# A change to a kernel

A Trainium2 kernel in raw Bass. Each change is traced through the code before it is run; then its result is given, and at the end why.

## The kernel

This version passes the check below. Parts that the changes do not touch are left out, as marked.

~~~python
from contextlib import ExitStack
import concourse.bass as bass
from concourse import mybir
P = 128
ALU = mybir.AluOpType
ACT = mybir.ActivationFunctionType
F32 = mybir.dt.float32
F16 = mybir.dt.float16
BF16 = mybir.dt.bfloat16
I32 = mybir.dt.int32
U32 = mybir.dt.uint32
AX = mybir.AxisListType
def hyena_ffn_kernel(nc, x, W_in, b_in, k0, k1, gamma, beta, W_out, b_out, w_gate, w_up, w_down, out):
    T, D = x.shape[1], x.shape[2]
    K = k0.shape[2]
    H = w_gate.shape[0]
    NB = T // P
    KD = D // P
    HB = H // P
    CG = 16
    CH = CG // 2
# ... lines 22 to 28 stand in the diff
    CHUNK = 512
    TPC = CHUNK // P
    NCHUNK = T // CHUNK
    STEPS = NCHUNK * HB
    SG = STEPS // NG
    PAIRS = 3 * HB // 2
    W = 2 * K
    PER_V = D * 2 * W
# ... lines 37 to 41 left out
    KTOP = 2.0 ** 8
# ... lines 43 to 47 left out
    taps_seq = nc.dram_tensor("taps_seq", [2 * PER_V + K], F16, kind="Internal").ap()
    with ExitStack() as ctx:
        def sb(name, shape, dt=F32):
            return ctx.enter_context(nc.sbuf_tensor(name, shape, dt))
        def sem(name):
            return ctx.enter_context(nc.semaphore(name))
        def bank(name):
            return ctx.enter_context(nc.psum_tensor(name, [P, 512], F32))
        res = sb("res", [P, NB, D])
        xT = sb("xT", [P, 4, T], F16)
        x1y2 = sb("x1y2", [P, D, NB])
# ... lines 59 to 61 left out
        wq = sb("wq", [P, 2, KD, 3 * D], F16)
# ... lines 63 to 69 left out
        bias = sb("bias", [P, 3 * D])
        bout = sb("bout", [P, D])
        ident32 = sb("ident32", [P, P])
        stats = sb("stats", [P, 8, 6])
        mv = sb("mv", [P, NB, 2])
        lns = sb("lns", [P, 8, NB])
        minus_half = sb("minus_half", [P, 8])
        gb = sb("gb", [P, 2, KD])
        gnorm = sb("gnorm", [P, 4, KD])
        ones = sb("ones", [P, P])
        pmw = sb("pmw", [P, P])
        dgm = sb("dgm", [P, P])
        kmax = sb("kmax", [P, 2, KD, 2])
# ... lines 83 to 87 left out
        r1, r2, r1p, nmr, ls0, r2r = (lns[:, i, :] for i in range(6))
        y1f = ybuf[:, 0:2 * D].rearrange("p (c b) -> p c b", b=NB)
        y1hl = ybuf[:, 2 * D:4 * D].bitcast(F16).rearrange("p (e c b) -> p e c b", e=2, b=NB)
        xn = ybuf[:, :].rearrange("p (r d) -> p r d", d=D)
# ... lines 92 to 101 left out
        win = borrow("b0", band_flat[0], KD * 3 * D).rearrange("p (k n) -> p k n", k=KD)
        wgm = borrow("b0", band_flat[0], KD * 3 * D).rearrange("p (k n) -> p k n", k=KD)
        tsq = borrow("b0", band_flat[0], 3 * D)
        gu_int = borrow("b1", band_flat[1], 2 * HB * D).bitcast(I32).rearrange("p (u d) -> p u d", d=D)
        kin = borrow("b1", band_flat[1], KD * 2 * K).rearrange("p (h v t) -> p h v t", h=KD, v=2)
        wsq = borrow("x0", vx_flat[0], KD * 3 * D // 2).bitcast(BF16).rearrange("p (k n) -> p k n", k=KD)
        bbc = borrow("x0", vx_flat[0], KD * P).rearrange("p (k n) -> p k n", k=KD)
        kpd = sgh[:, :, :].rearrange("p a t -> p (a t)").bitcast(F16).rearrange("p (h v e w) -> p h v e w", h=KD, v=2, e=2)
        wd_int = borrow("x1", vx_flat[1], KD * H).bitcast(I32).rearrange("p (a h) -> p a h", a=KD)
        unit_f = borrow("x1", vx_flat[1], 2 * D).rearrange("p (r d) -> p r d", r=2)
        bin_row = borrow("h0", vhl_flat[0], 3 * D)
        scl = borrow("h1", vhl_flat[1], 3 * D)
# ... lines 114 to 121 left out
        bank_c = [bank(f"bank_c{i}") for i in range(2)]
# ... lines 123 to 128 left out
        x_loaded = [sem(f"x_loaded{i}") for i in range(NBATCH)]
        win_loaded, gb_loaded, bin_loaded, bout_loaded = sem("win_loaded"), sem("gb_loaded"), sem("bin_loaded"), sem("bout_loaded")
        k_loaded, wout_loaded, int_loaded = sem("k_loaded"), sem("wout_loaded"), sem("int_loaded")
        consts_ready = sem("consts_ready")
        dve_chain, pool_chain = sem("dve_chain"), sem("pool_chain")
# ... lines 134 to 146 stand in the diff
        proj_mm, proj_ev, vx_ready, vh_ready, vl_ready = (
            sem("proj_mm"), sem("proj_ev"), sem("vx_ready"), sem("vh_ready"), sem("vl_ready"))
        res_ready, bout_added = sem("res_ready"), sem("bout_added")
        band_loaded = [[sem(f"band_loaded{v}{h}") for h in range(2)] for v in range(2)]
        conv_mm = [sem(f"conv_mm{i}") for i in range(2)]
        lo_copied, c_added, y1_ready, y1h_ready, y1l_ready, y2_ready, ymax_ready = (
            sem("lo_copied"), sem("c_added"), sem("y1_ready"), sem("y1h_ready"), sem("y1l_ready"), sem("y2_ready"), sem("ymax_ready"))
        gate_mm, up_mm, sg_ready, h_ready, hh_ready, hl_ready, down_mm, folded = (
            sem("gate_mm"), sem("up_mm"), sem("sg_ready"), sem("h_ready"), sem("hh_ready"), sem("hl_ready"),
            sem("down_mm"), sem("folded"))
        wo_max, wo_tp, wo_rm, wo_all, wo_ready = sem("wo_max"), sem("wo_tp"), sem("wo_rm"), sem("wo_all"), sem("wo_ready")
        st_ready, ysc_ready, y_tp, yh_ready, yl_ready, out_mm, out_ready = (
            sem("st_ready"), sem("ysc_ready"), sem("y_tp"), sem("yh_ready"), sem("yl_ready"), sem("out_mm"), sem("out_ready"))
        out_stored = sem("out_stored")
# ... lines 161 to 165 left out
        def col(ap, i):
            return ap[:, i:i + 1]
# ... lines 168 to 172 left out
        def pair_dst(q, e):
            if q < HB:
                return wgu[:, e, :, 2 * q * P:2 * (q + 1) * P]
            j = q - HB
            return wd[:, e, 2 * j:2 * j + 2, :]
        def batch_of(b):
            return max(m for m in range(NBATCH) if CUTS[m] <= b)
        def banks_of(G):
            return None if G >= NG - 2 else NPB * (G // 2 + 1) + 2 * (G % 2)
# ... lines 182 to 197 stand in the diff
            for h in range(KD):
                for v in range(2):
                    dst = bass.AP(taps_seq.tensor, taps_seq.offset + v * PER_V + h * P * 2 * W, [[2 * W, P], [1, 2 * W]])
                    sp.dma_start(dst, kpd[:, h, v, :, :].rearrange("p e w -> p (e w)")).then_inc(kpad_stored, 16)
            tail = bass.AP(taps_seq.tensor, taps_seq.offset + 2 * PER_V, [[K, 1], [1, K]])
            sp.dma_start(tail, kpd[0:1, 0, 0, 0, 0:K]).then_inc(kpad_stored, 16)
            sp.wait_ge(kpad_stored, 16 * 5)
            for G in range(NG):
# ... lines 206 to 212 stand in the diff
                            sp.wait_ge(conv_mm[v], 2 * (G - 1) + h + 1)
                        src = bass.AP(taps_seq.tensor, taps_seq.offset + v * PER_V + (G * CG + h * CH) * 2 * W, [[1, P], [1, CH * 2 * W]])
                        sp.dma_start(bands[:, v, h * CH:(h + 1) * CH, :, :].rearrange("p c e w -> p (c e w)"), src).then_inc(band_loaded[v][h], 16)
            SB = 4
            for i in range(NB // SB):
                sp.wait_ge(out_ready, SB * i + SB)
                sp.dma_start(out_v[:, SB * i:SB * (i + 1), :], res[:, SB * i:SB * (i + 1), :]).then_inc(out_stored, 16)
            sp.wait_ge(out_stored, 16 * (NB // SB))
        @block.tensor
        def _(pe):
# ... lines 223 to 225 left out
            pe.wait_ge(wsq_ready, 2)
            for i in range(2):
                for k in range(KD):
# ... lines 229 to 248 stand in the diff
                    for k in range(KD):
                        last = mm(o, xr[:, b % 4, 2 * e + k, :], wq[:, f, k, D:2 * D], n == 0, n == 5)
                        n += 1
                last.then_inc(x1_mm, 1)
            def project(n, b):
                r = n // NPB
# ... lines 255 to 262 left out
            def transpose_pair(q):
                pe.wait_ge(unit_ready, q + 1)
                if q > 0:
                    pe.wait_ge(unit_l, q)
                for k in range(2):
                    for r in range(2):
                        last = nc.tensor.transpose(w_bank[:, (2 * k + r) * P:(2 * k + r + 1) * P], unit_f[:, r, k * P:(k + 1) * P], ident32[:, :])
                last.then_inc(unit_tp, 1)
            def beta_weights():
                pe.wait_ge(bbc_ready, 1)
                for i in range(2):
                    for k in range(KD):
                        last = mm(bank_p[i][:, 0:half], bbc[:, k, :], win[:, k, i * half:(i + 1) * half], k == 0, k == KD - 1)
                last.then_inc(beta_mm, 1)
            def scale_columns():
                pe.wait_ge(scl_ready, 1)
                for i in range(6):
                    last = mm(w_bank[:, i:i + 1], scl[:, i * P:(i + 1) * P], ident32[:, 0:1], True, True)
                last.then_inc(sdg_mm, 1)
# ... lines 282 to 302 stand in the diff
                    if p % PB == 0 and p // PB >= 2:
                        pe.wait_ge(proj_ev, p // PB - 1)
# ... lines 305 to 312 stand in the diff
                terms = [(0, 0), (1, 0)] + ([(0, 1)] if general else [])
                if i < 8:
                    o, u, free, done = ((bank_g, h, sg_ready, gate_mm), (bank_u, HB + h, h_ready, up_mm))[i // 4]
# ... lines 316 to 326 left out
            def down_part(n, i, general):
                h = n % HB
                if i == 0:
                    pe.wait_ge(hh_ready, n + 1)
                    pe.wait_ge(hl_ready, n + 1)
                    if h == 0 and n > 0:
                        pe.wait_ge(folded, 2 * (n // HB))
# ... lines 334 to 362 left out
            def conv_channel(G, v, i):
                r, g = divmod(G, 2)
                if i % CH == 0:
                    pe.wait_ge(band_loaded[v][i // CH], 16 * (G + 1))
                if v == 0 and i == 0:
                    if g == 0:
# ... lines 369 to 375 stand in the diff
                half_unit = 4 * G + 2 * v + i // CH
                if i % CH == 0 and half_unit >= 2:
                    pe.wait_ge(c_added, half_unit - 1)
                src = vhl[:, r % 2, :, g * CG + i, :] if v == 0 else y1hl[:, :, i, :]
                o = bank_c[i // CH][:, (i % CH) * 2 * NB:(i % CH + 1) * 2 * NB].rearrange("p (e b) -> p e b", e=2)
# ... lines 381 to 388 left out
            def find_wo_max():
                pe.wait_ge(proj_ev, NPB * NR - 1)
                pe.wait_ge(wo_max, 1)
                nc.tensor.transpose(bank_p[0][:, 0:P], pmw[:, :], ident32[:, :]).then_inc(wo_tp, 1)
            def spread_wo_max():
# ... lines 394 to 403 stand in the diff
                    if G == 0:
                        ffn_step(0, general)
# ... lines 406 to 408 left out
                    if G == NG - 2:
                        spread_wo_max()
                    project_beside(banks_of(G), SG * G + 1, general)
                    if G < NG - 1:
                        convolve_beside(G, 1, SG * G + 2, general)
                    else:
                        convolve(G, 1)
                        ffn_step(SG * G + 2, general)
# ... lines 417 to 425 stand in the diff
                body(True)
            with pe.Else():
# ... lines 428 to 450 left out
            pe.wait_ge(y2_ready, 2 * NG)
            for b in range(NB + 2):
                if b < NB:
                    transpose_y(b)
                if b >= 2:
                    project_out(b - 2)
# ... lines 457 to 463 stand in the diff
            ):
                act.dma_start(dst, src).then_inc(s, 16)
            act.wait_ge(consts_ready, 1)
            nc.scalar.activation(cst[:, 20:21], minus_half[:, 0:1], ACT.Silu)
            act.wait_ge(gnorm_ready, 1)
            act.wait_ge(win_loaded, 16)
            for k in range(KD):
                nc.scalar.activation(wsq[:, k, :], win[:, k, :], ACT.Square, scale=gnorm[:, 0, k:k + 1]).then_inc(wsq_ready, 1)
            def normalise(b):
                if b in CUTS:
# ... lines 474 to 480 stand in the diff
                               x_bank[b % 3][:, 0:D].rearrange("p (k t) -> p k t", k=KD)).then_inc(xh_ready, 1)
            def reverse_x(b):
                act.wait_ge(xl_ready, b + 1)
# ... lines 484 to 489 stand in the diff
                nc.scalar.copy(vhl[:, r % 2, 0, :, PB * m:PB * (m + 1)], vx[:, r % 2, 0, :, PB * m:PB * (m + 1)]).then_inc(vh_ready, 1)
            def round_pair(q):
                act.wait_ge(unit_tp, q + 1)
# ... lines 493 to 513 stand in the diff
                    act.wait_ge(hl_ready, n - 1)
                nc.scalar.activation(sgh[:, n % 2, :], bank_g[:, :], ACT.Silu, scale=c(C_GS)).then_inc(sg_ready, 1)
# ... lines 516 to 526 left out
            def round_y1(G):
# ... lines 528 to 530 left out
                nc.scalar.activation(y1hl[:, 0, :, :], y1f[:, :, :], ACT.Copy, scale=Y1_SCALE).then_inc(y1h_ready, 1)
            act.wait_ge(ffn_consts, 1)
# ... lines 533 to 553 left out
            def scale_y(b):
                if b >= 4:
                    act.wait_ge(y_tp, b - 3)
                nc.scalar.activation(ysc[:, b % 4, :], x1y2[:, :, b:b + 1].rearrange("p c o -> p (c o)"), ACT.Copy,
                                     scale=col(st[:, 0, :], b)).then_inc(ysc_ready, 1)
# ... lines 559 to 571 left out
        def _(dve):
            chain = [0]
            def link(ins):
                chain[0] += 1
                ins.then_inc(dve_chain, 1)
                dve.wait_ge(dve_chain, chain[0])
            def power_of_two(dst, src, scale):
                link(nc.vector.tensor_scalar(dst, src, TINY, None, ALU.max))
# ... lines 580 to 609 stand in the diff
                blocks = slice(PB * m, PB * (m + 1))
                r2b = bass.AP(r2.tensor, r2.offset + PB * m, [r2.ap[0], [0, 2 * CR], [1, PB]])
                nc.vector.tensor_tensor(vx[:, r % 2, :, :, blocks].rearrange("p i c b -> p (i c) b"),
                                        bank_p[n % 2][:, :].rearrange("p (b c) -> p c b", b=PB), r2b, ALU.mult).then_inc(proj_ev, 1)
            def split_pair(q):
                dve.wait_ge(unit_h, q + 1)
                nc.vector.tensor_tensor(pair_dst(q, 1), w_bank[:, :].rearrange("p (k t) -> p k t", k=2), pair_dst(q, 0),
                                        ALU.subtract).then_inc(unit_l, 1)
            def column_scales():
                dve.wait_ge(norm_mm, 1)
                for i in range(2):
                    cols = slice(i * half, (i + 1) * half)
                    last = nc.vector.scalar_tensor_tensor(out=tsq[:, cols], in0=bank_c[i][:, 0:half], scalar=4.0 * D,
                                                          in1=tsq[:, cols], op0=ALU.mult, op1=ALU.add)
                link(last)
# ... lines 625 to 637 stand in the diff
                    cols = slice(i * half, (i + 1) * half)
                    last = nc.vector.tensor_tensor(bin_row[:, cols], bank_p[i][:, 0:half], bin_row[:, cols], ALU.add)
                last.then_inc(bin_ready, 1)
            def ffn_constants():
# ... lines 642 to 650 left out
                link(power_of_two(c(C_HS), c(C_T), TOP))
                link(nc.vector.reciprocal(c(C_FS), c(C_HS)))
                link(nc.vector.tensor_tensor(c(C_FS), c(C_FS), c(C_REC + 1), ALU.mult))
                link(nc.vector.tensor_tensor(c(C_FS), c(C_FS), c(C_REC + 2), ALU.mult))
# ... lines 655 to 661 stand in the diff
            link(nc.vector.tensor_tensor(gnorm[:, 3, :], gnorm[:, 0, :], gnorm[:, 1, :], ALU.max))
            nc.vector.scalar_tensor_tensor(out=gnorm[:, 0, :], in0=gnorm[:, 2, :], scalar=0.5, in1=gnorm[:, 3, :],
                                           op0=ALU.mult, op1=ALU.add).then_inc(gnorm_ready, 1)
            dve.wait_ge(consts_ready, 1)
# ... lines 666 to 708 stand in the diff
                nc.vector.scalar_tensor_tensor(out=sgh[:, n % 2, :], in0=bank_u[:, :], scalar=c(C_HS), in1=sgh[:, n % 2, :],
                                               op0=ALU.mult, op1=ALU.mult).then_inc(h_ready, 1)
            def split_h(n):
                dve.wait_ge(hh_ready, n + 1)
                nc.vector.tensor_tensor(hhl[:, n % 3, 1, :], sgh[:, n % 2, :], hhl[:, n % 3, 0, :], ALU.subtract).then_inc(hl_ready, 1)
            def fold(chunk):
                dve.wait_ge(down_mm, HB * (chunk + 1))
                dve.wait_ge(bout_added, TPC * (chunk + 1))
                for a in range(2):
                    tiles = res[:, TPC * chunk + 2 * a:TPC * chunk + 2 * a + 2, :].rearrange("p b d -> p (b d)")
                    nc.vector.scalar_tensor_tensor(out=tiles, in0=bank_d[a][:, :], scalar=c(C_FS), in1=tiles,
                                                   op0=ALU.mult, op1=ALU.add).then_inc(folded, 1)
            def add_halves(G, v, h):
# ... lines 722 to 725 left out
                nc.vector.tensor_tensor(y1f[:, h * CH:(h + 1) * CH, :], o[:, 0, :, :], conv_lo[:, h, :, :], ALU.add).then_inc(c_added, 1)
# ... lines 727 to 734 left out
            def output_weights():
# ... lines 736 to 745 left out
                nc.vector.tensor_reduce(pmw[:, 0:1], wout[:, :, :].rearrange("p k n -> p (k n)"), AX.X, ALU.max,
                                        apply_absolute_value=True).then_inc(wo_max, 1)
# ... lines 748 to 816 left out
        def _(pool):
            chain = [0]
            def link(ins):
                chain[0] += 1
                ins.then_inc(pool_chain, 1)
                pool.wait_ge(pool_chain, chain[0])
# ... lines 823 to 831 left out
                                         pattern=[[1, P]], channel_multiplier=1))
            nc.gpsimd.memset(kpd[:, :, :, :, :].rearrange("p h v e w -> p (h v e w)").bitcast(F32), 0.0).then_inc(consts_ready, 1)
# ... lines 834 to 849 stand in the diff
                tile = vx[:, r % 2, :, :, PB * m:PB * (m + 1)]
                row = bias[:, :]
                off = bass.AP(row.tensor, row.offset + r * CR, [row.ap[0], [2 * D, 2], [1, CR], [0, PB]])
                nc.gpsimd.tensor_tensor(tile, tile, off, ALU.add).then_inc(vx_ready, 1)
            def split_v(n):
                r, m = divmod(n, NPB)
                blocks = slice(PB * m, PB * (m + 1))
                pool.wait_ge(vh_ready, n + 1)
                nc.gpsimd.tensor_tensor(vhl[:, r % 2, 1, :, blocks], vx[:, r % 2, 0, :, blocks], vhl[:, r % 2, 0, :, blocks],
                                        ALU.subtract).then_inc(vl_ready, 1)
            def pair(q):
                src, s = pair_src(q)
# ... lines 862 to 910 stand in the diff
                r, g = divmod(G, 2)
                pool.wait_ge(c_added, 4 * G + 2 + h + 1)
                nc.gpsimd.tensor_tensor(x1y2[:, G * CG + h * CH:G * CG + (h + 1) * CH, :], y1f[:, h * CH:(h + 1) * CH, :],
                                        vx[:, r % 2, 1, g * CG + h * CH:g * CG + (h + 1) * CH, :], ALU.mult).then_inc(y2_ready, 1)
            for G in range(NG):
# ... lines 916 to 920 left out
                if banks_of(G) is not None:
                    add_bias(banks_of(G))
                    split_v(banks_of(G))
                    add_bias(banks_of(G) + 1)
# ... lines 925 to 930 stand in the diff
    import numpy as np
    import concourse.bacc as bacc
# ... lines 933 to 943 left out
~~~

## The check

Each version is built for the chip and then run in the instruction-level simulator with its race detector on. The run must end, and the outputs must be finite and agree with the reference within bounds. A version can fail by a data race, a semaphore race, a deadlock, NaN or inf, wrong values, a read of memory that it has not written, or a refusal by the build. The simulator fills memory that was never written with NaN and refuses most reads of bytes that still belong to an earlier tile.

## Change 1, to the kernel above

~~~diff
--- before.py
+++ after.py
@@ -22,7 +22,11 @@
     NG = D // CG
     CR = 32
     NR = D // CR
-    CUTS = (0, 4, 12, 20, 28, NB)
+    CUTS = (0, 4, 8, 16, 24, NB)
+    LAG = 8
+    NA = 20
+    JA = 6
+    PAIR0 = 20
     NBATCH = len(CUTS) - 1
     PB = 8
     NPB = NB // PB
@@ -134,13 +138,14 @@
         gnorm_ready, wsq_ready, norm_mm = sem("gnorm_ready"), sem("wsq_ready"), sem("norm_mm")
         bbc_ready, beta_mm, bin_ready = sem("bbc_ready"), sem("beta_mm"), sem("bin_ready")
         scl_ready, wgs_ready, wqh_ready, wql_ready, bias_ready = (
-            sem("scl_ready"), sem("wgs_ready"), sem("wqh_ready"), sem("wql_ready"), sem("bias_ready"))
+            sem("scl_ready"), [sem(f"wgs_ready{k}") for k in range(2)], sem("wqh_ready"), [sem(f"wql_ready{k}") for k in range(2)],
+            sem("bias_ready"))
         kscale_ready, kpad_ready, kpad_stored = sem("kscale_ready"), sem("kpad_ready"), sem("kpad_stored")
         sdg_mm, sdg_ready = sem("sdg_mm"), sem("sdg_ready")
         stats_ready, r_ready, r2_ready, r2r_ready = sem("stats_ready"), sem("r_ready"), sem("r2_ready"), sem("r2r_ready")
-        xn_ready, x_tp, xh_ready, xl_ready, xr_ready = (
-            sem("xn_ready"), sem("x_tp"), sem("xh_ready"), sem("xl_ready"), sem("xr_ready"))
-        x1_mm, x1_ready = sem("x1_mm"), sem("x1_ready")
+        xna_ready, xnp_ready, x_tp, xh_ready, xl_ready, xr_ready = (
+            sem("xna_ready"), sem("xnp_ready"), sem("x_tp"), sem("xh_ready"), sem("xl_ready"), sem("xr_ready"))
+        x1_mm, x1a_ready, x1v_ready, x1_biased = sem("x1_mm"), sem("x1a_ready"), sem("x1v_ready"), sem("x1_biased")
         pm_ready, pm_tp, rm_ready, max_mm = sem("pm_ready"), sem("pm_tp"), sem("rm_ready"), sem("max_mm")
         ffn_consts = sem("ffn_consts")
         unit_ready, unit_tp, unit_h, unit_l = sem("unit_ready"), sem("unit_tp"), sem("unit_h"), sem("unit_l")
@@ -182,16 +187,21 @@
         block = ctx.enter_context(nc.Block())
         @block.sync
         def _(sp):
-            for m in range(NBATCH):
+            def load_x(m):
                 s = slice(CUTS[m], CUTS[m + 1])
                 sp.dma_start(res[:, s, :], x_v[:, s, :]).then_inc(x_loaded[m], 16)
-                if m == 1:
-                    for h in range(KD):
-                        sp.dma_start(kin[:, h, 0, :], k0[0, h * P:(h + 1) * P, :]).then_inc(k_loaded, 16)
-                        sp.dma_start(kin[:, h, 1, :], k1[0, h * P:(h + 1) * P, :]).then_inc(k_loaded, 16)
+            load_x(0)
+            sp.dma_start(win[:, :, :], W_in.rearrange("(k p) n -> p k n", p=P)).then_inc(win_loaded, 16)
+            load_x(1)
+            load_x(2)
+            for h in range(KD):
+                sp.dma_start(kin[:, h, 0, :], k0[0, h * P:(h + 1) * P, :]).then_inc(k_loaded, 16)
+                sp.dma_start(kin[:, h, 1, :], k1[0, h * P:(h + 1) * P, :]).then_inc(k_loaded, 16)
             sp.dma_start(gu_int[:, 0:HB, :], w_gate.rearrange("(u p) d -> p u d", p=P)).then_inc(int_loaded, 16)
+            load_x(3)
             sp.dma_start(gu_int[:, HB:2 * HB, :], w_up.rearrange("(u p) d -> p u d", p=P)).then_inc(int_loaded, 16)
             sp.dma_start(wd_int[:, :, :], w_down.rearrange("(a p) h -> p a h", p=P)).then_inc(int_loaded, 16)
+            load_x(4)
             sp.dma_start(bout[:, :], bass.AP(b_out.tensor, b_out.offset, [[0, P], [1, D]])).then_inc(bout_loaded, 16)
             sp.dma_start(wout[:, :, :], W_out.rearrange("(k p) n -> p k n", p=P)).then_inc(wout_loaded, 16)
             sp.wait_ge(kpad_ready, 2)
@@ -206,7 +216,8 @@
                 for v in range(2):
                     for h in range(2):
                         if G == 0 and v == 0:
-                            sp.wait_ge(wql_ready, 2)
+                            for k in range(KD):
+                                sp.wait_ge(wql_ready[k], 1)
                         elif G == 0:
                             sp.wait_ge(unit_ready, HB)
                         else:
@@ -229,20 +240,28 @@
                     last = mm(bank_c[i][:, 0:half], ones16, wsq[:, k, i * half:(i + 1) * half], k == 0, k == KD - 1)
             last.then_inc(norm_mm, 1)
             def transpose_x(b):
-                pe.wait_ge(xn_ready, b + 1)
+                if b < NA:
+                    pe.wait_ge(xna_ready, b + 1)
+                else:
+                    pe.wait_ge(xnp_ready, b - NA + 1)
                 if b >= 3:
                     pe.wait_ge(xl_ready, b - 2)
-                if b in CUTS:
-                    s = slice(b, CUTS[batch_of(b) + 1])
-                    pe.wait_ge(r2_ready, batch_of(b) + 1)
+                if b - 2 in CUTS:
+                    s = slice(b - 2, CUTS[batch_of(b - 2) + 1])
+                    pe.wait_ge(r2_ready, batch_of(b - 2) + 1)
                     mm(x_bank[b % 3][:, D:D + s.stop - s.start], flip, r2[:, s], True, True)
                 for k in range(KD):
                     last = nc.tensor.transpose(x_bank[b % 3][:, k * P:(k + 1) * P], xn[:, b % 4, k * P:(k + 1) * P], ident32[:, :])
                 last.then_inc(x_tp, 1)
+            def x1_evicted(j):
+                if j < JA:
+                    pe.wait_ge(x1a_ready, j + 1)
+                else:
+                    pe.wait_ge(x1v_ready, j - JA + 1)
             def project_x1(b):
                 pe.wait_ge(xr_ready, b + 1)
                 if b >= 4 and b % 2 == 0:
-                    pe.wait_ge(x1_ready, b - 2)
+                    x1_evicted(b // 2 - 2)
                 o = bank_c[(b // 2) % 2][:, (b % 2) * D:(b % 2 + 1) * D]
                 n = 0
                 for e, f in ((0, 0), (1, 0), (0, 1)):
@@ -282,21 +301,20 @@
             def first_stage(b):
                 if b < NB:
                     transpose_x(b)
-                if b == 2:
-                    beta_weights()
-                if b == 3:
+                if b == 5:
                     scale_columns()
-                if b == 4:
+                if b == LAG:
                     pe.wait_ge(wqh_ready, 2)
-                    pe.wait_ge(wql_ready, 2)
-                if b == 11:
+                    for k in range(KD):
+                        pe.wait_ge(wql_ready[k], 1)
+                if b == 15:
                     pe.wait_ge(pm_ready, 1)
                     nc.tensor.transpose(w_bank[:, 0:P], pmw[:, :], ident32[:, :]).then_inc(pm_tp, 1)
-                if b == 13:
+                if b == 17:
                     pe.wait_ge(rm_ready, 1)
                     mm(w_bank[:, 0:4], ones[:, :], dgm[:, 0:4], True, True).then_inc(max_mm, 1)
-                p = b - 4
-                if p >= 0:
+                p = b - LAG
+                if 0 <= p < NB:
                     project_x1(p)
                     if p == 0:
                         pe.wait_ge(bin_ready, 1)
@@ -305,8 +323,8 @@
                     last = project(p // PB, p)
                     if p % PB == PB - 1:
                         last.then_inc(proj_mm, 1)
-                if b >= 16 and b % 2 == 0 and (b - 16) // 2 < PAIRS:
-                    transpose_pair((b - 16) // 2)
+                if b > PAIR0 and (b - PAIR0) % 2 == 1 and (b - PAIR0) // 2 < PAIRS:
+                    transpose_pair((b - PAIR0) // 2)
             def ffn_part(n, i, general):
                 h = n % HB
                 tok = slice(n // HB * CHUNK, (n // HB + 1) * CHUNK)
@@ -369,7 +387,8 @@
                         pe.wait_ge(vh_ready, NPB * (r + 1))
                         pe.wait_ge(vl_ready, NPB * (r + 1))
                     if G == 0:
-                        pe.wait_ge(x1_ready, NB)
+                        x1_evicted(NB // 2 - 2)
+                        x1_evicted(NB // 2 - 1)
                 if v == 1 and i == 0:
                     pe.wait_ge(y1h_ready, G + 1)
                     pe.wait_ge(y1l_ready, G + 1)
@@ -394,10 +413,6 @@
                 pe.wait_ge(wo_rm, 1)
                 mm(bank_p[0][:, 0:4], ones[:, :], dgm[:, 0:4], True, True).then_inc(wo_all, 1)
             def body(general):
-                for b in range(FORK, NB + 4):
-                    first_stage(b)
-                pe.wait_ge(unit_h, PAIRS)
-                pe.wait_ge(unit_l, PAIRS)
                 for G in range(NG):
                     if G == NG - 2:
                         find_wo_max()
@@ -417,9 +432,11 @@
                 for n in (STEPS - 2, STEPS - 1):
                     for i in range(8):
                         down_part(n, i, general)
-            FORK = 17
-            for b in range(FORK):
+            beta_weights()
+            for b in range(NB + LAG):
                 first_stage(b)
+            pe.wait_ge(unit_h, PAIRS)
+            pe.wait_ge(unit_l, PAIRS)
             pe.wait_ge(ffn_consts, 1)
             general = pe.value_load(flag[0:1, 0:1], min_val=0, max_val=1)
             with pe.If(general > 0):
@@ -457,7 +474,6 @@
         @block.scalar
         def _(act):
             for dst, src, s in (
-                (win[:, :, :], W_in.rearrange("(k p) n -> p k n", p=P), win_loaded),
                 *((gb[:, i, k:k + 1], a[k * P:(k + 1) * P].rearrange("(p o) -> p o", o=1), gb_loaded)
                   for i, a in enumerate((gamma, beta)) for k in range(KD)),
                 (bin_row[:, :], bass.AP(b_in.tensor, b_in.offset, [[0, P], [1, 3 * D]]), bin_loaded),
@@ -474,7 +490,7 @@
                     act.wait_ge(r_ready, batch_of(b) + 1)
                 if b >= 4:
                     act.wait_ge(x_tp, b - 3)
-                nc.scalar.activation(xn[:, b % 4, :], res[:, b, :], ACT.Identity, bias=col(nmr, b), scale=col(r1, b)).then_inc(xn_ready, 1)
+                nc.scalar.activation(xn[:, b % 4, :], res[:, b, :], ACT.Identity, bias=col(nmr, b), scale=col(r1, b)).then_inc(xna_ready, 1)
             def round_x(b):
                 act.wait_ge(x_tp, b + 1)
                 nc.scalar.copy(xT[:, 0:KD, b * P:(b + 1) * P],
@@ -484,6 +500,14 @@
                 if b >= 4:
                     act.wait_ge(x1_mm, b - 3)
                 nc.scalar.copy(xr[:, b % 4, :, ::-1], xT[:, :, b * P:(b + 1) * P]).then_inc(xr_ready, 1)
+            def evict_x1(j):
+                act.wait_ge(x1_mm, 2 * j + 2)
+                for b in (2 * j, 2 * j + 1):
+                    if b in CUTS:
+                        act.wait_ge(r2r_ready, batch_of(b) + 1)
+                    o = bank_c[j % 2][:, (b % 2) * D:(b % 2 + 1) * D]
+                    last = nc.scalar.activation(x1y2[:, :, b:b + 1].rearrange("p c o -> p (c o)"), o, ACT.Copy, scale=col(r2r, b))
+                last.then_inc(x1a_ready, 1)
             def round_v(n):
                 r, m = divmod(n, NPB)
                 act.wait_ge(vx_ready, n + 1)
@@ -493,21 +517,23 @@
                 nc.scalar.copy(pair_dst(q, 0), w_bank[:, :].rearrange("p (k t) -> p k t", k=2)).then_inc(unit_h, 1)
             normalise(0)
             normalise(1)
-            for b in range(NB + 6):
-                if b + 2 < NB:
+            for b in range(NB + LAG + 5):
+                if b + 2 < NA:
                     normalise(b + 2)
                 if b < NB:
                     round_x(b)
                 if b == 2:
                     for k in range(KD):
-                        act.wait_ge(wgs_ready, k + 1)
+                        act.wait_ge(wgs_ready[k], 1)
                         nc.scalar.copy(wq[:, 0, k, :], wgm[:, k, :]).then_inc(wqh_ready, 1)
-                if 0 <= b - 2 < NB:
-                    reverse_x(b - 2)
-                if b >= 17 and b % 2 == 1 and (b - 17) // 2 < PAIRS:
-                    round_pair((b - 17) // 2)
-                if b >= 13 and (b - 13) % PB == 0:
-                    round_v((b - 13) // PB)
+                if 0 <= b - LAG + 2 < NB:
+                    reverse_x(b - LAG + 2)
+                if b >= LAG + 2 and (b - LAG) % 2 == 0 and (b - LAG) // 2 - 1 < JA:
+                    evict_x1((b - LAG) // 2 - 1)
+                if b > PAIR0 and (b - PAIR0) % 2 == 1 and (b - PAIR0) // 2 < PAIRS:
+                    round_pair((b - PAIR0) // 2)
+                if b >= LAG + 10 and (b - LAG - 10) % PB == 0 and (b - LAG - 10) // PB < NPB:
+                    round_v((b - LAG - 10) // PB)
             def silu(n):
                 act.wait_ge(gate_mm, n + 1)
                 if n >= 2:
@@ -580,30 +606,32 @@
                 link(nc.vector.reciprocal(dst, dst))
                 link(nc.vector.tensor_scalar(dst.bitcast(U32), dst.bitcast(U32), EXPONENT, None, ALU.bitwise_and))
                 return nc.vector.tensor_scalar(dst, dst, scale, None, ALU.mult)
-            def layernorm_stats(m):
-                dve.wait_ge(x_loaded[m], 16)
-                for b in range(CUTS[m], CUTS[m + 1]):
-                    last = nc.vector.bn_stats(stats[:, b - CUTS[m], :], res[:, b, :])
-                link(last)
-                for b in range(CUTS[m], CUTS[m + 1]):
-                    last = nc.vector.bn_aggr(mv[:, b, :], stats[:, b - CUTS[m], :])
-                last.then_inc(stats_ready, 1)
+            def layernorm_stats(first, last):
+                for b in range(first, last):
+                    if b in CUTS:
+                        dve.wait_ge(x_loaded[batch_of(b)], 16)
+                    ins = nc.vector.bn_stats(stats[:, b % 8, :], res[:, b, :])
+                link(ins)
+                for b in range(first, last):
+                    ins = nc.vector.bn_aggr(mv[:, b, :], stats[:, b % 8, :])
+                if last in CUTS:
+                    ins.then_inc(stats_ready, 1)
             def split_x(b):
                 dve.wait_ge(xh_ready, b + 1)
-                if b in CUTS:
-                    s = slice(b, CUTS[batch_of(b) + 1])
+                if b - 2 in CUTS:
+                    s = slice(b - 2, CUTS[batch_of(b - 2) + 1])
                     nc.vector.tensor_copy(r2r[:, s], x_bank[b % 3][:, D:D + s.stop - s.start]).then_inc(r2r_ready, 1)
                 nc.vector.tensor_tensor(xT[:, KD:2 * KD, b * P:(b + 1) * P], x_bank[b % 3][:, 0:D].rearrange("p (k t) -> p k t", k=KD),
                                         xT[:, 0:KD, b * P:(b + 1) * P], ALU.subtract).then_inc(xl_ready, 1)
-            def evict_x1(b):
-                dve.wait_ge(x1_mm, b + 1 if b % 2 else b + 2)
-                if b == 0:
-                    dve.wait_ge(bias_ready, 1)
-                if b in CUTS:
-                    dve.wait_ge(r2r_ready, batch_of(b) + 1)
-                o = bank_c[(b // 2) % 2][:, (b % 2) * D:(b % 2 + 1) * D]
-                nc.vector.scalar_tensor_tensor(out=x1y2[:, :, b:b + 1].rearrange("p c o -> p (c o)"), in0=o, scalar=col(r2r, b),
-                                               in1=bias[:, D:2 * D], op0=ALU.mult, op1=ALU.add).then_inc(x1_ready, 1)
+            def evict_x1(j):
+                dve.wait_ge(x1_mm, 2 * j + 2)
+                for b in (2 * j, 2 * j + 1):
+                    if b in CUTS:
+                        dve.wait_ge(r2r_ready, batch_of(b) + 1)
+                pair = slice(2 * j, 2 * j + 2)
+                scales = bass.AP(r2r.tensor, r2r.offset + 2 * j, [r2r.ap[0], [0, D], [1, 2]])
+                nc.vector.tensor_tensor(x1y2[:, :, pair], bank_c[j % 2][:, :].rearrange("p (b c) -> p c b", b=2), scales,
+                                        ALU.mult).then_inc(x1v_ready, 1)
             def scale_bank(n):
                 r, m = divmod(n, NPB)
                 dve.wait_ge(proj_mm, n + 1)
@@ -625,13 +653,11 @@
                 link(nc.vector.tensor_scalar(scl.bitcast(I32), tsq.bitcast(I32), 1, EXPONENT, ALU.logical_shift_right, ALU.bitwise_and))
                 nc.vector.tensor_scalar(scl.bitcast(I32), scl.bitcast(I32), -1.0, float(205 << 23), ALU.mult, ALU.add).then_inc(scl_ready, 1)
                 dve.wait_ge(scl_ready, 1)
-                for k in range(KD):
-                    nc.vector.scalar_tensor_tensor(out=wgm[:, k, :], in0=win[:, k, :], scalar=gb[:, 0, k:k + 1], in1=scl,
-                                                   op0=ALU.mult, op1=ALU.mult).then_inc(wgs_ready, 1)
+                nc.vector.scalar_tensor_tensor(out=wgm[:, 0, :], in0=win[:, 0, :], scalar=gb[:, 0, 0:1], in1=scl,
+                                               op0=ALU.mult, op1=ALU.mult).then_inc(wgs_ready[0], 1)
             def split_input_weights():
-                for k in range(KD):
-                    dve.wait_ge(wqh_ready, k + 1)
-                    nc.vector.tensor_tensor(wq[:, 1, k, :], wgm[:, k, :], wq[:, 0, k, :], ALU.subtract).then_inc(wql_ready, 1)
+                dve.wait_ge(wqh_ready, 1)
+                nc.vector.tensor_tensor(wq[:, 1, 0, :], wgm[:, 0, :], wq[:, 0, 0, :], ALU.subtract).then_inc(wql_ready[0], 1)
             def input_bias():
                 dve.wait_ge(beta_mm, 1)
                 for i in range(2):
@@ -655,7 +681,7 @@
                 link(nc.vector.tensor_scalar(c(C_FS), c(C_FS), 1.0 / 127.0 / 127.0, None, ALU.mult))
                 link(nc.vector.tensor_reduce(c(C_T), c(C_MAX, 3), AX.X, ALU.max))
                 nc.vector.tensor_scalar(flag[:, :], c(C_T), EXACT, None, ALU.is_gt).then_inc(ffn_consts, 1)
-            layernorm_stats(0)
+            layernorm_stats(0, 4)
             dve.wait_ge(gb_loaded, 16 * 2 * KD)
             link(nc.vector.scalar_tensor_tensor(out=gnorm[:, 0:2, :], in0=gb[:, :, :], scalar=-1.0, in1=gb[:, :, :], op0=ALU.mult, op1=ALU.max))
             nc.vector.tensor_tensor(gnorm[:, 2, :], gnorm[:, 0, :], gnorm[:, 1, :], ALU.min)
@@ -666,43 +692,51 @@
             for k in range(KD):
                 last = nc.vector.tensor_scalar(bbc[:, k, :], ones[:, :], gb[:, 1, k:k + 1], None, ALU.mult)
             last.then_inc(bbc_ready, 1)
-            layernorm_stats(1)
             dve.wait_ge(bin_loaded, 16)
             link(nc.vector.scalar_tensor_tensor(out=tsq, in0=bin_row, scalar=2.0, in1=bin_row, op0=ALU.mult, op1=ALU.mult))
-            column_scales()
-            dve.wait_ge(k_loaded, 64)
-            link(nc.vector.tensor_reduce(kmax[:, 0, :, :], kin[:, :, :, :], AX.X, ALU.max, apply_absolute_value=True))
-            power_of_two(kmax[:, 1, :, :].rearrange("p h v -> p (h v)"), kmax[:, 0, :, :].rearrange("p h v -> p (h v)"), KTOP).then_inc(kscale_ready, 1)
-            for b in range(1, NB + 7):
-                if b in (3, 10, 13):
-                    layernorm_stats({3: 2, 10: 3, 13: 4}[b])
+            for b in range(1, NB + LAG + 5):
+                if b == 1:
+                    layernorm_stats(4, 8)
+                elif b in (2, 3, 4):
+                    layernorm_stats(3 * b + 2, min(3 * b + 5, 16))
+                elif b + 11 < NB:
+                    layernorm_stats(b + 11, b + 12)
                 if b - 1 < NB:
                     split_x(b - 1)
-                if b == 4:
+                if b == 1:
+                    column_scales()
+                if b == 2:
                     split_input_weights()
+                if b == 6:
                     input_bias()
                     dve.wait_ge(sdg_mm, 1)
                     nc.vector.tensor_copy(sdg[:, :], w_bank[:, 0:6]).then_inc(sdg_ready, 1)
-                if 0 <= b - 6 < NB and b % 2 == 1:
-                    evict_x1(b - 7)
-                    evict_x1(b - 6)
-                if b >= 12 and (b - 12) % PB == 0:
-                    scale_bank((b - 12) // PB)
-                if b == 9:
-                    dve.wait_ge(int_loaded, 48)
-                    for i, src in enumerate((gu_int[:, 0:HB, :].rearrange("p u d -> p (u d)"),
-                                             gu_int[:, HB:2 * HB, :].rearrange("p u d -> p (u d)"),
-                                             wd_int[:, :, :].rearrange("p a h -> p (a h)"))):
-                        last = nc.vector.tensor_reduce(pmw[:, i:i + 1], src, AX.X, ALU.max, apply_absolute_value=True)
-                    last.then_inc(pm_ready, 1)
-                if b == 12:
+                if b == 7:
+                    dve.wait_ge(k_loaded, 64)
+                    link(nc.vector.tensor_reduce(kmax[:, 0, :, :], kin[:, :, :, :], AX.X, ALU.max, apply_absolute_value=True))
+                    power_of_two(kmax[:, 1, :, :].rearrange("p h v -> p (h v)"), kmax[:, 0, :, :].rearrange("p h v -> p (h v)"),
+                                 KTOP).then_inc(kscale_ready, 1)
+                if b >= LAG + 2 and (b - LAG) % 2 == 0 and JA <= (b - LAG) // 2 - 1 < NB // 2:
+                    evict_x1((b - LAG) // 2 - 1)
+                if b >= LAG + 8 and (b - LAG - 8) % PB == 0 and (b - LAG - 8) // PB < NPB:
+                    scale_bank((b - LAG - 8) // PB)
+                if b in (12, 13, 14):
+                    if b == 12:
+                        dve.wait_ge(int_loaded, 48)
+                    i = b - 12
+                    src = (gu_int[:, 0:HB, :].rearrange("p u d -> p (u d)"), gu_int[:, HB:2 * HB, :].rearrange("p u d -> p (u d)"),
+                           wd_int[:, :, :].rearrange("p a h -> p (a h)"))[i]
+                    last = nc.vector.tensor_reduce(pmw[:, i:i + 1], src, AX.X, ALU.max, apply_absolute_value=True)
+                    if b == 14:
+                        last.then_inc(pm_ready, 1)
+                if b == 16:
                     dve.wait_ge(pm_tp, 1)
                     link(nc.vector.tensor_reduce(c(C_T), w_bank[:, 0:P], AX.X, ALU.max))
                     nc.vector.tensor_scalar(dgm[:, :], ident32[:, :], c(C_T), None, ALU.mult).then_inc(rm_ready, 1)
-                if b == 14:
+                if b == 18:
                     ffn_constants()
-                if b >= 18 and b % 2 == 0 and (b - 18) // 2 < PAIRS:
-                    split_pair((b - 18) // 2)
+                if b > PAIR0 + 1 and (b - PAIR0) % 2 == 0 and (b - PAIR0) // 2 - 1 < PAIRS:
+                    split_pair((b - PAIR0) // 2 - 1)
             def hidden(n):
                 dve.wait_ge(sg_ready, n + 1)
                 dve.wait_ge(up_mm, n + 1)
@@ -834,16 +868,22 @@
             def layernorm_scales(m):
                 pool.wait_ge(stats_ready, m + 1)
                 s = slice(CUTS[m], CUTS[m + 1])
-                mean, var, half_power = mv[:, s, 0], mv[:, s, 1], minus_half[:, 0:s.stop - s.start]
+                mean, var = mv[:, s, 0], mv[:, s, 1]
+                half_power = minus_half[:, 0:s.stop - s.start]
                 link(nc.gpsimd.tensor_scalar(ls0[:, s], var, EPS, None, ALU.add))
                 link(nc.gpsimd.tensor_tensor(r1[:, s], ls0[:, s], half_power, ALU.pow))
-                nc.gpsimd.tensor_scalar(r1p[:, s], r1[:, s], 1.0, None, ALU.add)
                 link(nc.gpsimd.tensor_tensor(nmr[:, s], mean, r1[:, s], ALU.mult))
                 nc.gpsimd.tensor_scalar(nmr[:, s], nmr[:, s], -1.0, None, ALU.mult).then_inc(r_ready, 1)
                 link(nc.gpsimd.tensor_tensor(ls0[:, s], var, r1[:, s], ALU.mult))
                 link(nc.gpsimd.tensor_tensor(ls0[:, s], ls0[:, s], r1[:, s], ALU.mult))
                 link(nc.gpsimd.tensor_scalar(ls0[:, s], ls0[:, s], EPS, None, ALU.add))
                 nc.gpsimd.tensor_tensor(r2[:, s], ls0[:, s], half_power, ALU.pow).then_inc(r2_ready, 1)
+                nc.gpsimd.tensor_scalar(r1p[:, s], r1[:, s], 1.0, None, ALU.add)
+            def normalise(b):
+                if b == NA or b in CUTS:
+                    pool.wait_ge(r_ready, batch_of(b) + 1)
+                pool.wait_ge(x_tp, b - 3)
+                nc.gpsimd.tensor_scalar(xn[:, b % 4, :], res[:, b, :], col(r1, b), col(nmr, b), ALU.mult, ALU.add).then_inc(xnp_ready, 1)
             def add_bias(n):
                 r, m = divmod(n, NPB)
                 pool.wait_ge(proj_ev, n + 1)
@@ -862,49 +902,80 @@
                 if q > 0:
                     pool.wait_ge(unit_tp, q)
                 nc.gpsimd.tensor_scalar(unit_f[:, :, :], src, s, None, ALU.mult).then_inc(unit_ready, 1)
-            def taps():
+            spans = ((kin[:, :, 0, ::-1], slice(P, 2 * P)), (kin[:, :, 1, :], slice(P - 1, 2 * P - 1)))
+            def scale_taps(h):
                 pool.wait_ge(kscale_ready, 1)
-                for h in range(KD):
-                    for v in range(2):
-                        last = nc.gpsimd.tensor_scalar(kin[:, h, v, :], kin[:, h, v, :], kmax[:, 1, h, v:v + 1], None, ALU.mult)
-                link(last)
-                spans = ((kin[:, :, 0, ::-1], slice(P, 2 * P)), (kin[:, :, 1, :], slice(P - 1, 2 * P - 1)))
+                for v in range(2):
+                    last = nc.gpsimd.tensor_scalar(kin[:, h, v, :], kin[:, h, v, :], kmax[:, 1, h, v:v + 1], None, ALU.mult)
+                if h == KD - 1:
+                    link(last)
+            def round_taps():
                 for v, (taps, where) in enumerate(spans):
                     last = nc.gpsimd.tensor_copy(kpd[:, :, v, 0, where], taps)
                 link(last)
-                for v, (taps, where) in enumerate(spans):
-                    nc.gpsimd.tensor_tensor(kpd[:, :, v, 1, where], taps, kpd[:, :, v, 0, where], ALU.subtract).then_inc(kpad_ready, 1)
+            def split_taps(v):
+                taps, where = spans[v]
+                nc.gpsimd.tensor_tensor(kpd[:, :, v, 1, where], taps, kpd[:, :, v, 0, where], ALU.subtract).then_inc(kpad_ready, 1)
+            def add_x1_bias(G):
+                if G == 0:
+                    pool.wait_ge(x1a_ready, JA)
+                    pool.wait_ge(x1v_ready, NB // 2 - JA)
+                tile = x1y2[:, G * CG:(G + 1) * CG, :]
+                row = bias[:, :]
+                off = bass.AP(row.tensor, row.offset + D + G * CG, [row.ap[0], [1, CG], [0, NB]])
+                nc.gpsimd.tensor_tensor(tile, tile, off, ALU.add).then_inc(x1_biased, 1)
             def residual(b):
-                pool.wait_ge(xn_ready, b + 1)
+                if b < NA:
+                    pool.wait_ge(xna_ready, b + 1)
+                else:
+                    pool.wait_ge(xnp_ready, b - NA + 1)
                 link(nc.gpsimd.tensor_scalar(res[:, b, :], res[:, b, :], col(r1p, b), col(nmr, b), ALU.mult, ALU.add))
                 nc.gpsimd.tensor_tensor(res[:, b, :], res[:, b, :], bout[:, :], ALU.add).then_inc(bout_added, 1)
             layernorm_scales(0)
-            layernorm_scales(1)
-            taps()
-            layernorm_scales(2)
-            pool.wait_ge(bin_ready, 1)
-            nc.gpsimd.tensor_tensor(bias[:, :], bin_row, scl, ALU.mult).then_inc(bias_ready, 1)
-            layernorm_scales(3)
-            add_bias(0)
-            layernorm_scales(4)
-            pool.wait_ge(ffn_consts, 1)
-            for q in range(PAIRS):
-                if q == 3 or q == 7:
-                    add_bias((q + 1) // 4)
-                pair(q)
-                if q in (1, 5):
-                    split_v(q // 4)
-            split_v(2)
+            pool.wait_ge(win_loaded, 16)
+            pool.wait_ge(gb_loaded, 16 * 2 * KD)
+            link(nc.gpsimd.tensor_scalar(wgm[:, 1, :], win[:, 1, :], gb[:, 0, 1:2], None, ALU.mult))
+            pool.wait_ge(scl_ready, 1)
+            nc.gpsimd.tensor_tensor(wgm[:, 1, :], wgm[:, 1, :], scl, ALU.mult).then_inc(wgs_ready[1], 1)
+            for b in range(1, NB + LAG + 5):
+                if b == 1:
+                    layernorm_scales(1)
+                if b == 2:
+                    pool.wait_ge(wqh_ready, 2)
+                    nc.gpsimd.tensor_tensor(wq[:, 1, 1, :], wgm[:, 1, :], wq[:, 0, 1, :], ALU.subtract).then_inc(wql_ready[1], 1)
+                if b == 5:
+                    layernorm_scales(2)
+                if b == 7:
+                    pool.wait_ge(bin_ready, 1)
+                    nc.gpsimd.tensor_tensor(bias[:, :], bin_row, scl, ALU.mult).then_inc(bias_ready, 1)
+                if b in (8, 9):
+                    scale_taps(b - 8)
+                if b == 10:
+                    round_taps()
+                if b in (11, 12):
+                    split_taps(b - 11)
+                if b == 13:
+                    layernorm_scales(3)
+                if b == 21:
+                    layernorm_scales(4)
+                if NA <= b + 2 < NB:
+                    normalise(b + 2)
+                if b >= LAG + 9 and (b - LAG - 9) % PB == 0 and (b - LAG - 9) // PB < NPB:
+                    add_bias((b - LAG - 9) // PB)
+                if b >= LAG + 11 and (b - LAG - 11) % PB == 0 and (b - LAG - 11) // PB < NPB:
+                    split_v((b - LAG - 11) // PB)
+                if b == PAIR0:
+                    pool.wait_ge(ffn_consts, 1)
+                if b >= PAIR0 and (b - PAIR0) % 2 == 0 and (b - PAIR0) // 2 < PAIRS:
+                    pair((b - PAIR0) // 2)
+            add_x1_bias(0)
             pool.wait_ge(bout_loaded, 16)
-            residual(0)
-            residual(1)
-            add_bias(3)
-            residual(2)
-            residual(3)
-            split_v(3)
+            for b in range(TPC):
+                residual(b)
             def gate_1(G, h):
                 chans = slice(h * CH, (h + 1) * CH)
                 pool.wait_ge(c_added, 4 * G + h + 1)
+                pool.wait_ge(x1_biased, G + 1)
                 nc.gpsimd.tensor_tensor(y1f[:, chans, :], y1f[:, chans, :], x1y2[:, G * CG + h * CH:G * CG + (h + 1) * CH, :],
                                         ALU.mult).then_inc(y1_ready, 1)
             def gate_2(G, h):
@@ -925,6 +996,8 @@
                     split_v(banks_of(G) + 1)
                 gate_2(G, 0)
                 gate_2(G, 1)
+                if G < NG - 1:
+                    add_x1_bias(G + 1)
 _INS = ["L0_attn_x", "L0_attn_W_in", "L0_attn_b_in", "L0_attn_k0", "L0_attn_k1", "L0_attn_gamma", "L0_attn_beta",
         "L0_attn_W_out", "L0_attn_b_out", "L0_ffn_w_gate", "L0_ffn_w_up", "L0_ffn_w_down"]
 def kernel(**inputs):
~~~

### Trace

1. Hunks in diff order.
- CUTS becomes (0,4,8,16,24,NB); LAG=8, NA=20, JA=6, PAIR0=20 are new.
- Semaphores: wgs_ready and wql_ready become lists; xn_ready splits into xna/xnp; x1_ready into x1a/x1v; x1_biased is new.
- SP: load order, `win` moves to SP, band wait on both wql.
- PE: r2 flip two blocks later, x1 waits, first stage lag 8, loop moved before the `If`.
- ACT: normalises b<20, evicts x1 pairs 0..5.
- DVE: statistics in pieces, half of the weight scaling, evicts pairs 6..15, new trip numbers.
- Pool: other weight half, normalises b>=20, taps in pieces, `add_x1_bias` per channel group, `r1p` last.

2. Sizes. `CUTS` ended at 28 before NB and four-block stores suit NB=32, NPB=4, NCHUNK=8. KD=2 gives D=256, NG=16. The body uses steps SG*G+0..2, so SG=3, STEPS=48, HB=6 and PAIRS=9.

3. Is every pair handled within the shorter PE loop? PE runs b=0..39; pairs sit at odd b=21..37, q=0..8. ACT uses the same b; DVE even b=22..38; Pool even b=20..36. All nine are covered, and `unit_h`, `unit_l` reach PAIRS.

4. Statistics: (0,4) gives stats_ready 1, (4,8) gives 2, (8,11),(11,14),(14,16) gives 3, single blocks at b=5..12 end at 24 and give 4, b=20 ends at 32 and gives 5. Each new batch begins a call with its `x_loaded` wait. Slots b%8 are rewritten after the earlier `bn_aggr`, which the `link(ins)` of a call between the two covers, and within a call `link(ins)` separates stats from aggr.

5. r2 flip. b-2 in CUTS gives b=2,6,10,18,26, with r2_ready 1..5. Pool produces them before the loop and at b=1,5,13,21. Columns D..D+8 fit a 512-column bank. The bank is reused after `xl_ready` b-2, and the r2r copy precedes that increment on strict-FIFO DVE. `split_x` copies at the same b. r2 read in `scale_bank(3)` is covered because PE waited r2_ready 5 at b=26 before proj_mm 4.

6. Startup cycle? PE needs wsq and bbc, both free of x. ACT normalises 0..3 from r_ready 1. DVE b=1 needs xh_ready 1, then makes scl. Pool sits on scl_ready before its loop; nothing DVE b=1 needs comes from beyond that wait. Pool then gives wgs_ready[1] and r_ready 2, which ACT b=2 needs. ACT copies wq, giving wqh 1 to DVE b=2 and wqh 2 to Pool b=2. No cycle.

7. PE b=5 scale_columns, DVE b=6 sdg, bin_ready, Pool b=7 bias. PE b=8 waits wql on both entries and bin_ready: all made earlier. `beta_weights` writes bank_p; the first projection waits bin_ready, after DVE read it. Norm results in bank_c are read before scl, so before wql[0], which PE waits for.

8. Middle chain: DVE b=14 pm_ready, PE b=15, DVE b=16 rm_ready, PE b=17, DVE b=18 ffn_consts, Pool b=20 pair(0), PE b=21. w_bank was last read before ffn_consts. Pool b=20 normalises block 22 before blocking, so PE blocks 20..22 are served. Pool b=25 normalises 27 before proj_ev 2, from DVE b=24 and PE b=23. Closed.

9. x1 ring. ACT pair j runs at b=2j+10 on x1_mm 2j+2, made at PE b=2j+9. PE at p=4 waits x1a 1, at p=14 x1a 6, at p=16 x1v 1, and at conv start x1v 9 and 10. Each wait concerns the bank being rewritten. Could the ACT and DVE split leave a reader behind? The wait for j=5 at p=14 covers ACT's last read. r2r for pairs 6 and 7 (batch 2) was written by DVE at b=11, with a link at b=12 before use at b=22. ACT waits r2r_ready 1,2,3 at blocks 0,4,8.

10. Operand shapes: bank_c as [P,256,2], scales stepped [0,D],[1,2], output x1y2[:, :, pair]. One PSUM input, one SBUF: legal on DVE. ACT Copy with a column scale has the same form as scale_y. Pool's eviction work is SBUF only, which matters since the Trainium skill (PSUM page) forbids GpSimd any PSUM operand.

11. Bias on x1: DVE no longer adds it. `add_x1_bias(0)` waits x1a 6 and x1v 10, so all columns exist; `gate_1(G)` waits x1_biased G+1, and group G+1 is biased after gate_2(G), which writes only group G. The offset D+G*CG selects the middle third of bias, as the removed `bias[:, D:2 * D]`. Each channel is biased once. `bias` itself is followed by scale_taps's link before add_bias.

12. xn ring. ACT fills 0..19, Pool 20..31, each after x_tp b-3, so slot b%4 is free. `residual` rewrites res only after xna or xnp. `r1p` now follows r2_ready, but only Pool reads it, and later links on Pool stand between. Its elementwise reads stay on the same partitions, so the cross-core warning in the Trainium skill (GPSIMD page) is not met.

13. Weights: Pool waits win_loaded and all 64 of gb_loaded; link lies between its two in-place steps. DVE reaches win through norm_mm, wsq_ready, win_loaded. DMA into b0 waits both wql; PE's beta read of win is covered by kpad_ready, after bin_ready. For b1, unit_ready 6 covers gate and up pairs; tap reads precede kpad_ready.

14. Tails: scale_bank at DVE b=16,24,32,40; add_bias at 17..41; round_v at 18..42; split_v at 19..43; all loops reach 44. reverse_x ends at ACT b=37, before PE's last p=31 at b=39.

15. sgh overlays kpd, so silu(0) must follow the kpad store. The ordering line is not printed; the removed first_stage trips held no kpad_stored wait, so nothing visible of it was lost. Other uses of old names would lie in left-out lines and cannot be judged.

16. The riskiest new access is PE rewriting bank_c across the ACT-to-DVE handoff, closed by `x1_evicted(b // 2 - 2)`. No printed line leads to a failure; the forecast is a pass.

Verdict before the run: it passes the check (chance of passing: 85 in 100).

### Result

The version passed the check. It also gave the right result on a Trainium2 chip.

## Why change 1 passed

A near version failed with a data race:

~~~text
RaceCondition: Single-core race (core 0)
READ(gb) without proper synchronization with prior op WRITE(gb) that updates gb_loaded to 32, but this READ only waited on gb_loaded >= 0. The prior op is SDMA packets on HWDGE queue of Activation (qActDynamicHW) engines 0,1,2,3,4,5,6,7,8,9,10,11,12,13,14,15 (#1 on engine 0).
Prior Instruction I-10815 : ACT DMACopy out=[dt.float32@gb_set+1:[[4, 128], [1, 1]]] in=[dt.float32@in_L0_attn_gamma_set+128:[[1, 128], [1, 1]]] queue=qActDynamicHW mode=Copy oob_is_err=True cce_op=AluOpType.bypass single_packet=False ant_dge_precooked=True  update:S[gb_loaded]+=16
[cut]
~~~

From that version to this one:

~~~diff
--- before.py
+++ after.py
@@ -934,4 +934,5 @@
             layernorm_scales(0)
             pool.wait_ge(win_loaded, 16)
+            pool.wait_ge(gb_loaded, 16 * 2 * KD)
             link(nc.gpsimd.tensor_scalar(wgm[:, 1, :], win[:, 1, :], gb[:, 0, 1:2], None, ALU.mult))
             pool.wait_ge(scl_ready, 1)
~~~

The change gives Pool half of the input weight scaling: `wgm[:, 1, :], win[:, 1, :], gb[:, 0, 1:2]`. Before it, DVE did both halves after its own `dve.wait_ge(gb_loaded, 16 * 2 * KD)`. Pool reaches its read after `layernorm_scales(0)` and `win_loaded`. The first waits only for `stats_ready`, which DVE raises in `layernorm_stats(0, 4)`, ahead of its own wait for `gb_loaded`. The second covers a different DMA, on the SP queue. `scl_ready` comes one instruction too late.

The line `pool.wait_ge(gb_loaded, 16 * 2 * KD)` closes this. Four gamma and beta DMAs of 16 each make 64, so it waits for all of them.

The near version differs by that line alone. Its message names a read of `gb` that "only waited on gb_loaded >= 0" against the gamma DMA writing `gb_set+1`, the column `gb[:, 0, 1:2]`, which brings the semaphore to 32. The part shown does not name the reader. It is Pool's `tensor_scalar`: the added wait stands directly before it, it is the only printed Pool read of `gb`, and the printed DVE reads follow DVE's own wait.

The rule comes from the message and the DMA page of the Trainium skill: data has landed only at the full completion count, and the reading engine needs an order on it.

The trace in hindsight. The forecast was right. Step 13 holds the deciding check: Pool waits `win_loaded` "and all 64 of gb_loaded", and 16 * 2 * 2 is 64. It did not say that nothing earlier on Pool covers `gb`, and step 16 named the `bank_c` handoff as riskiest instead; no printed run leaves out that handoff's wait. One detail of step 13 is false: Pool's two weight steps are not both in place. The first reads `win[:, 1, :]` and writes `wgm[:, 1, :]`, and only the second is in place. Had `wgm` shared the bytes of `win`, the first would have raced with ACT's `Square` and PE's `beta_weights`, which read `win` with no order against it. The check on the link is unaffected. Step 2's SG=3, and so HB=6 and PAIRS=9, is inferred, since H is not printed. Step 15 rested on a left-out line ordering `silu(0)` after the tap store, and step 8's last read of `w_bank` partly on left-out lines of `ffn_constants`. The pass answers both doubts for the simulator, and the chip run gave the right result.

To carry over. When work moves to another engine, list each DMA-loaded operand it reads and check that the new engine waits for that load's full count, directly or through a chain, before the first read; the old engine's wait does not carry over.
